# A change to a kernel

A Trainium2 kernel in Tile for eight cores. Each change is traced through the code before it is run; then its result is given, and at the end why.

## The inputs

From the reference program:

~~~python
kernel_name = 'mk_seq_preln_d1_jaxref_r8_008e20'
~~~

The reference program's inputs, by name, type and shape, before any split over the cores:

~~~text
L0_attn_x: bfloat16 [32, 256, 128]
L0_attn_W_in: bfloat16 [512, 128]
L0_attn_conv_w: bfloat16 [256, 1, 4]
L0_attn_conv_b: bfloat16 [256]
L0_attn_W_gate: bfloat16 [96, 256]
L0_attn_W_delta: bfloat16 [256, 64]
L0_attn_delta_bias: bfloat16 [256]
L0_attn_A_log: bfloat16 [256, 16]
L0_attn_D: bfloat16 [256]
L0_attn_W_out: bfloat16 [128, 256]
L0_ffn_gate_w: bfloat16 [8, 128]
L0_ffn_w_gate: bfloat16 [8, 128, 176]
L0_ffn_w_up: bfloat16 [8, 128, 176]
L0_ffn_w_down: bfloat16 [8, 176, 128]
L0_ffn_sw_gate: bfloat16 [128, 352]
L0_ffn_sw_up: bfloat16 [128, 352]
L0_ffn_sw_down: bfloat16 [352, 128]
~~~

## The kernel

This version passes the check below. Lines that stand in the diff are not repeated here, as marked.

~~~python
import numpy as np
import ml_dtypes
import concourse.bass as bass
from concourse import mybir
from concourse.kernels.custom_comms.mesh import tile_mesh_allgather_device
ALU = mybir.AluOpType
AF = mybir.ActivationFunctionType
BF = mybir.dt.bfloat16
F32 = mybir.dt.float32
AX = mybir.AxisListType.X
CORES = ("core_a", "core_b", "hbm")
GROUPS = [list(range(8))]
H2 = 2
NG = 2
S = 16
E = 8
FE = 176
NF = E * FE
NSH = 352
def input_shard_spec():
    return {"L0_attn_x": (CORES, None, None)}
def kernel(tc, ins, outs):
    nc = tc.nc
    out = outs[0][:, :, :]
    V, G, A, PE, SP = nc.vector, nc.gpsimd, nc.scalar, nc.tensor, nc.sync
    I = {k[3:]: v[(slice(None),) * len(v.shape)] for k, v in ins.items()}
    x_d = I["attn_x"]
    cst = np.zeros((128, 192), np.float32)
    cst[:, :128] = np.eye(128)
    cst[:, 128:] = np.tile(np.eye(64), (2, 1))
    cst_d = nc.inline_tensor(cst.astype(ml_dtypes.bfloat16), name="cst")
    with (
        tc.tile_pool(name="w", bufs=1) as wp,
        tc.tile_pool(name="act", bufs=1) as ap,
        tc.tile_pool(name="rot", bufs=2) as rp,
# ... lines 36 to 114 stand in the diff
            for b in range(nb):
                V.bn_stats(out=st[:, b, :], in_=src[:, b, :])
            for b in range(nb):
                V.bn_aggr(out=mv[:, b, :], in_=st[:, b, :])
            ve = rp.tile([128, nb], F32, name="ve")
            V.tensor_scalar(out=ve[:], in0=mv[:, :, 1], scalar1=1e-5, scalar2=None, op0=ALU.add)
            rs = rp.tile([128, nb], F32, name="rs")
            G.tensor_tensor(out=rs[:], in0=ve[:], in1=npow[:, :nb], op=ALU.pow)
            return mv, rs
        def normalise(dst, src, mv, rs, nb, eng):
            if eng is A:
                nm = rp.tile([128, nb], F32, name="nm")
                V.scalar_tensor_tensor(out=nm[:], in0=mv[:, :, 0], scalar=-1.0, in1=rs[:], op0=ALU.mult, op1=ALU.mult)
            for b in range(nb):
                if eng is A:
                    A.activation(dst[:, b, :], src[:, b, :], AF.Identity, scale=rs[:, b:b + 1], bias=nm[:, b:b + 1])
# ... lines 131 to 175 stand in the diff
        xrT = wp.tile([128, 4, 2, 128], BF, name="xrT")
        segs = []
        nsplit = 0
        for j in range(11):
            e0 = (128 * j) // FE
            e1 = (128 * j + 127) // FE
            if e0 == e1:
                segs.append([(e0, None)])
            else:
                segs.append([(e0, nsplit), (e1, nsplit + 1)])
                nsplit += 2
        wuz = wp.tile([128, nsplit, 128], BF, name="wuz")
        def prep_late():
            gs = wp.tile([8, 1], F32, name="gs")
            V.tensor_reduce(out=gs[:], in_=gw_[:], axis=AX, op=ALU.add)
            V.tensor_scalar(out=gs[:], in0=gs[:], scalar1=1.0 / 128, scalar2=None, op0=ALU.mult)
            gf = wp.tile([8, 128], F32, name="gf")
            V.tensor_scalar(out=gf[:], in0=gw_[:], scalar1=gs[:], scalar2=None, op0=ALU.subtract)
            gh = wp.tile([8, 2, 128], BF, name="gh")
            V.tensor_copy(out=gh[:, 0, :], in_=gf[:])
            V.tensor_tensor(out=gh[:, 1, :], in0=gf[:], in1=gh[:, 0, :], op=ALU.subtract)
            pt = mm_bank("pt1", BF, 1024)
            for a in range(2):
                PE.transpose(pt[:, a * 128:(a + 1) * 128], wo_[:, a * 128:(a + 1) * 128], ident)
            for i in range(2):
                PE.transpose(pt[:, 256 + 8 * i:264 + 8 * i], gh[:, i, :], ident[:8, :8])
            V.tensor_copy(out=wout[:], in_=pt[:, :256].rearrange("p (a h) -> p a h", a=2))
            V.tensor_copy(out=gwc[:], in_=pt[:, 256:272].rearrange("p (i e) -> p i e", i=2))
            pw = mm_bank("pw")
            for a in range(2):
                for i in range(2):
                    PE.matmul(pw[:, a * 8:a * 8 + 8], wo_[:, a * 128:(a + 1) * 128], gwc[:, i, :], start=(i == 0), stop=(i == 1))
            for a in range(2):
                V.tensor_copy(out=wog[:, a, 0, :], in_=pw[:, a * 8:a * 8 + 8])
                V.tensor_tensor(out=wog[:, a, 1, :], in0=pw[:, a * 8:a * 8 + 8], in1=wog[:, a, 0, :], op=ALU.subtract)
# ... lines 211 to 217 stand in the diff
                for e, z in segs[j]:
                    if z is not None:
# ... lines 220 to 330 stand in the diff
            g, q = divmod(n, 2)
            xb = px.tile([128, 2, 256], F32, name="xb", tag="x")
            for b in range(4):
                PE.matmul(xb[:].rearrange("p s (t b) -> p s b t", b=4)[:, :, b, :], duT[g][64 * q:64 * q + 64, b, a, :],
                          dgb[g][64 * q:64 * q + 64, b, 2 * sp:2 * sp + 2, :], start=True, stop=True)
            xbs[k] = xb
# ... lines 337 to 375 stand in the diff
                    for a in range(2):
# ... lines 377 to 408 stand in the diff
            V.tensor_reduce(out=zz[:, 0, :], in_=ex[:], axis=AX, op=ALU.add)
            V.tensor_reduce(out=zz[:, 1, :], in_=em[:], axis=AX, op=ALU.add)
            den = rp.tile([128, 2], F32, name="den")
            V.scalar_tensor_tensor(out=den[:], in0=zz[:, 0, :], scalar=1e-20, in1=zz[:, 1, :], op0=ALU.mult, op1=ALU.add)
            rd = rp.tile([128, 2], F32, name="rd")
            V.reciprocal(out=rd[:], in_=den[:])
            cm = rp.tile([128, 2, 8], BF, name="cm")
# ... lines 416 to 434 stand in the diff
                    o = pu[:, i * 256:(i + 1) * 256]
                    if j >= 11:
                        PE.matmul(o, wu[:, j * 128:(j + 1) * 128], xT[:], start=True, stop=True)
                    else:
# ... lines 439 to 448 stand in the diff
                        for c in range(2):
                            PE.matmul(pcb[:, (2 * i + c) * 128:(2 * i + c + 1) * 128],
# ... lines 451 to 493 stand in the diff
        def run(gen):
            for _ in gen:
# ... lines 496 to 533 stand in the diff
                    except StopIteration:
                        side.remove(gen)
            for gen in side:
                run(gen)
            run(stage_c(3, True))
~~~

## The check

Each version is built for the chip and then run in the instruction-level simulator with its race detector on. The run must end, and the outputs must be finite and agree with the reference within bounds. A version can fail by a data race, a semaphore race, a deadlock, NaN or inf, wrong values, a read of memory that it has not written, or a refusal by the build. The simulator fills memory that was never written with NaN and refuses most reads of bytes that still belong to an earlier tile. Tile gives a tile its slot at its first write; tiles of one tag take their slots in the order in which the code first writes them, while other ready work may be reordered; a deadlock over slots is found when the kernel is built.

## Change 1, to the kernel above

~~~diff
--- before.py
+++ after.py
@@ -36,79 +36,79 @@
         tc.tile_pool(name="dr", bufs=1, space=bass.MemoryType.DRAM) as dp,
         tc.tile_pool(name="psx", bufs=2, space=bass.MemoryType.PSUM) as px,
         tc.tile_pool(name="psm", bufs=4, space=bass.MemoryType.PSUM) as pm,
-        tc.tile_pool(name="psy", bufs=2, space=bass.MemoryType.PSUM) as py,
+        tc.tile_pool(name="psy", bufs=1, space=bass.MemoryType.PSUM) as py,
     ):
         def mm_bank(name, dt=F32, cols=512):
             return pm.tile([128, cols], dt, name=name, tag="mm")
+        ybank = [py.tile([128, 2, 256], F32, name=f"ybank{i}") for i in range(2)]
+        ycount = [0]
+        def y_half():
+            i = ycount[0]
+            ycount[0] += 1
+            return ybank[i % 2][:, (i // 2) % 2, :]
         xt = [wp.tile([128, 4, 128], BF, name=f"x{g}") for g in range(NG)]
-        def load_x(g):
-            for q in range(2):
-                SP.dma_start(out=xt[g][64 * q:64 * q + 64].rearrange("p b d -> p (b d)"),
-                             in_=x_d[2 * g + q].rearrange("(t b) d -> t (b d)", b=4))
-        load_x(0)
+        xgd = x_d.rearrange("n (t b) d -> (n t) (b d)", b=4)
         cs = wp.tile([128, 192], BF, name="cs")
-        A.dma_start(out=cs[:], in_=cst_d[:, :])
         ident = cs[:, :128]
         win = wp.tile([128, 4, 128], BF, name="win")
-        A.dma_start(out=win[:], in_=I["attn_W_in"].rearrange("(a p) d -> p a d", p=128))
         cw = wp.tile([128, 2, 4], BF, name="cw")
+        wg_ = wp.tile([96, 256], BF, name="wgate")
+        wd_ = wp.tile([128, 2, 64], BF, name="wdelta")
+        cols = wp.tile([128, 3, 2], BF, name="cols")
+        alog = wp.tile([128, 2, S], BF, name="alog")
+        SP.dma_start(out=xt[0][:].rearrange("p b d -> p (b d)"), in_=xgd[:128])
+        A.dma_start(out=cs[:], in_=cst_d[:, :])
+        SP.dma_start(out=win[:], in_=I["attn_W_in"].rearrange("(a p) d -> p a d", p=128))
         A.dma_start(out=cw[:], in_=I["attn_conv_w"].rearrange("(a p) o k -> p a (o k)", p=128))
-        wg_ = wp.tile([96, 256], BF, name="wgate")
+        SP.dma_start(out=xt[1][:].rearrange("p b d -> p (b d)"), in_=xgd[128:])
+        A.dma_start(out=cols[:, 0], in_=I["attn_conv_b"].rearrange("(a p) -> p a", p=128))
         SP.dma_start(out=wg_[:], in_=I["attn_W_gate"])
-        wd_ = wp.tile([128, 2, 64], BF, name="wdelta")
         SP.dma_start(out=wd_[:], in_=I["attn_W_delta"].rearrange("(a p) r -> p a r", p=128))
-        rows = wp.tile([1, 2, 256], BF, name="rows")
-        SP.dma_start(out=rows[:, 0, :], in_=I["attn_conv_b"].unsqueeze(0))
-        SP.dma_start(out=rows[:, 1, :], in_=I["attn_delta_bias"].unsqueeze(0))
-        alog = wp.tile([128, 2, S], BF, name="alog")
-        A.dma_start(out=alog[:], in_=I["attn_A_log"].rearrange("(a p) s -> p a s", p=128))
-        dsk = wp.tile([128, 2], BF, name="dsk")
-        A.dma_start(out=dsk[:], in_=I["attn_D"].rearrange("(a p) -> p a", p=128))
-        load_x(1)
+        SP.dma_start(out=cols[:, 1], in_=I["attn_delta_bias"].rearrange("(a p) -> p a", p=128))
+        SP.dma_start(out=alog[:], in_=I["attn_A_log"].rearrange("(a p) s -> p a s", p=128))
+        SP.dma_start(out=cols[:, 2], in_=I["attn_D"].rearrange("(a p) -> p a", p=128))
         wo_ = wp.tile([128, 256], BF, name="wout")
-        SP.dma_start(out=wo_[:], in_=I["attn_W_out"])
         gw_ = wp.tile([8, 128], BF, name="gw")
-        SP.dma_start(out=gw_[:], in_=I["ffn_gate_w"])
-        xr = []
-        for n in range(4):
-            t = wp.tile([128, 2, 128], BF, name=f"xr{n}")
-            SP.dma_start(out=t[:].rearrange("p c d -> p (c d)"), in_=x_d[n].rearrange("(t c) d -> t (c d)", c=2))
-            xr.append(t)
+        xr = wp.tile([128, 4, 2, 128], BF, name="xr")
         wg = wp.tile([128, 14 * 128], BF, name="wg")
         wu = wp.tile([128, 14 * 128], BF, name="wu")
         wdn = wp.tile([128, 14, 128], BF, name="wdn")
-        G.memset(wg[:, NF + NSH:], 0.0)
-        G.memset(wu[:, NF + NSH:], 0.0)
-        G.memset(wdn[96:, 13, :], 0.0)
-        SP.dma_start(out=wg[:, :NF].rearrange("d (e f) -> d e f", e=E),
-                     in_=I["ffn_w_gate"].rearrange("e d f -> d e f"))
-        SP.dma_start(out=wg[:, NF:NF + NSH], in_=I["ffn_sw_gate"])
-        SP.dma_start(out=wu[:, :NF].rearrange("d (e f) -> d e f", e=E),
-                     in_=I["ffn_w_up"].rearrange("e d f -> d e f"))
-        SP.dma_start(out=wu[:, NF:NF + NSH], in_=I["ffn_sw_up"])
-        SP.dma_start(out=wdn[:, :11, :], in_=I["ffn_w_down"].rearrange("e f d -> (e f) d")
-                     .rearrange("(j p) d -> p j d", p=128))
-        SP.dma_start(out=wdn[:, 11:13, :], in_=I["ffn_sw_down"][:256].rearrange("(j p) d -> p j d", p=128))
-        SP.dma_start(out=wdn[:96, 13, :], in_=I["ffn_sw_down"][256:])
+        def load_late():
+            SP.dma_start(out=wo_[:], in_=I["attn_W_out"])
+            SP.dma_start(out=gw_[:], in_=I["ffn_gate_w"])
+            SP.dma_start(out=xr[:].rearrange("p n c d -> p n (c d)"), in_=x_d.rearrange("n (t c) d -> t n (c d)", c=2))
+            SP.dma_start(out=wu[:, :NF].rearrange("d (e f) -> d e f", e=E),
+                         in_=I["ffn_w_up"].rearrange("e d f -> d e f"))
+            SP.dma_start(out=wu[:, NF:NF + NSH], in_=I["ffn_sw_up"])
+            SP.dma_start(out=wg[:, :NF].rearrange("d (e f) -> d e f", e=E),
+                         in_=I["ffn_w_gate"].rearrange("e d f -> d e f"))
+            SP.dma_start(out=wg[:, NF:NF + NSH], in_=I["ffn_sw_gate"])
+            SP.dma_start(out=wdn[:, :11, :], in_=I["ffn_w_down"].rearrange("e f d -> (e f) d")
+                         .rearrange("(j p) d -> p j d", p=128))
+            SP.dma_start(out=wdn[:, 11:13, :], in_=I["ffn_sw_down"][:256].rearrange("(j p) d -> p j d", p=128))
+            SP.dma_start(out=wdn[:96, 13, :], in_=I["ffn_sw_down"][256:])
         xnT = [ap.tile([128, 2, 259], BF, name=f"xnT{g}") for g in range(NG)]
-        u = [ap.tile([128, 2, 512], BF, name=f"u{g}") for g in range(NG)]
+        u = [ap.tile([128, 2, 2, 256], BF, name=f"u{g}") for g in range(NG)]
         so = [ap.tile([128, 2, 2, 256], BF, name=f"so{g}") for g in range(NG)]
-        dl = [ap.tile([128, 2, 512], BF, name=f"dl{g}") for g in range(NG)]
-        du = [ap.tile([128, 2, 512], BF, name=f"du{g}") for g in range(NG)]
+        dl = [ap.tile([128, 2, 2, 256], BF, name=f"dl{g}") for g in range(NG)]
+        du = [ap.tile([128, 2, 2, 256], BF, name=f"du{g}") for g in range(NG)]
         duT = [ap.tile([128, 4, 2, 128], BF, name=f"duT{g}") for g in range(NG)]
         dgb = [ap.tile([128, 4, S, 64], BF, name=f"dgb{g}") for g in range(NG)]
         cbc = [ap.tile([128, 2, S, 256], BF, name=f"cbc{g}") for g in range(NG)]
         yg = [ap.tile([128, 2, 256], BF, name=f"yg{n}") for n in range(4)]
-        for g in range(NG):
-            G.memset(xnT[g][:, :, 0:3], 0.0)
-        ones = wp.tile([1, 512], BF, name="ones")
-        V.memset(ones[:], 1.0)
+        NR = 5
+        fring = [ap.tile([128, 2, 2, 256], BF, name=f"fr{i}") for i in range(NR)]
+        f1 = [ap.tile([128, 2, 2, 256], BF, name=f"f1_{i}") for i in range(16)]
+        bT = [ap.tile([128, 4, S], BF, name=f"bT{g}") for g in range(NG)]
         npow = wp.tile([128, 4], F32, name="npow")
-        V.memset(npow[:], -0.5)
-        def nat(ap_):
-            return ap_.rearrange("p (b q t) -> p q b t", b=4, q=2)
-        def tim(ap_):
-            return ap_.rearrange("p q (t b) -> p q b t", b=4)
+        ebase = wp.tile([128, 32], F32, name="ebase")
+        colf = wp.tile([128, 3, 2], F32, name="colf")
+        wint = wp.tile([128, 4, 256], BF, name="wint")
+        wot = wp.tile([128, 2, 128], BF, name="wot")
+        wbc = wp.tile([128, 2, 32], BF, name="wbc")
+        wz = wp.tile([128, 2, 256], BF, name="wz")
+        nega = wp.tile([128, 2, S], F32, name="nega")
+        ddiag = wp.tile([128, 2, 128], BF, name="ddiag")
         def ln_stats(src, nb):
             st = rp.tile([128, nb, 6], F32, name="st")
             mv = rp.tile([128, nb, 2], F32, name="mv")
@@ -131,45 +131,6 @@
                 else:
                     V.tensor_scalar(out=dst[:, b, :], in0=src[:, b, :], scalar1=mv[:, b, 0:1], scalar2=rs[:, b:b + 1],
                                     op0=ALU.subtract, op1=ALU.mult)
-        wint = wp.tile([128, 4, 256], BF, name="wint")
-        wot = wp.tile([128, 2, 128], BF, name="wot")
-        wbc = wp.tile([128, 2, 32], BF, name="wbc")
-        wz = wp.tile([128, 2, 256], BF, name="wz")
-        nega = wp.tile([128, 2, S], F32, name="nega")
-        ddiag = wp.tile([128, 2, 128], BF, name="ddiag")
-        def prep_in():
-            cwf = wp.tile([128, 2, 4], F32, name="cwf")
-            V.tensor_copy(out=cwf[:], in_=cw[:])
-            for a in range(2):
-                ps = mm_bank("ps_wint")
-                dg = rp.tile([128, 4, 128], BF, name="dgk")
-                for k in range(4):
-                    V.tensor_scalar(out=dg[:, k, :], in0=ident, scalar1=cwf[:, a, k:k + 1], scalar2=None, op0=ALU.mult)
-                PE.matmul(ps[:], win[:, a, :], dg[:].rearrange("p k h -> p (k h)"), start=True, stop=True)
-                A.copy(wint[:, :, a * 128:(a + 1) * 128], ps[:].rearrange("p (k h) -> p k h", k=4))
-        def prep_gate():
-            pt2 = mm_bank("pt2", BF, 1024)
-            for a in range(2):
-                PE.transpose(pt2[:64, a * 128:(a + 1) * 128], wd_[:, a, :], ident)
-            for a in range(2):
-                PE.transpose(pt2[:, 256 + a * 96:256 + a * 96 + 96], wg_[:, a * 128:(a + 1) * 128], ident[:96, :96])
-            for a in range(2):
-                PE.transpose(pt2[:, 512 + a * 128:512 + (a + 1) * 128], win[:, 2 + a, :], ident)
-            wdt = wp.tile([64, 256], BF, name="wdt")
-            V.tensor_copy(out=wdt[:], in_=pt2[:64, :256])
-            V.tensor_copy(out=wbc[:], in_=pt2[:, 256:448].rearrange("p (a h) -> p a h", a=2)[:, :, 64:96])
-            V.tensor_copy(out=wot[:], in_=pt2[:, 512:768].rearrange("p (a h) -> p a h", a=2))
-            psd = mm_bank("psd")
-            for a in range(2):
-                PE.matmul(psd[:, a * 256:(a + 1) * 256], wg_[:64, a * 128:(a + 1) * 128], wdt[:], start=True, stop=True)
-            A.copy(wz[:], psd[:].rearrange("p (a h) -> p a h", a=2))
-            A.activation(nega[:], alog[:], AF.Exp)
-            V.tensor_scalar(out=nega[:], in0=nega[:], scalar1=-1.0, scalar2=None, op0=ALU.mult)
-        def prep_d():
-            dskf = wp.tile([128, 2], F32, name="dskf")
-            V.tensor_copy(out=dskf[:], in_=dsk[:])
-            for a in range(2):
-                V.tensor_scalar(out=ddiag[:, a, :], in0=ident, scalar1=dskf[:, a:a + 1], scalar2=None, op0=ALU.mult)
         wout = wp.tile([128, 2, 128], BF, name="woutT")
         gwc = wp.tile([128, 2, 8], BF, name="gwc")
         wog = wp.tile([128, 2, 2, 8], BF, name="wog")
@@ -211,7 +172,7 @@
             px_ = mm_bank("pxr", BF, 1024)
             for n in range(4):
                 for c in range(2):
-                    PE.transpose(px_[:, (2 * n + c) * 128:(2 * n + c + 1) * 128], xr[n][:, c, :], ident)
+                    PE.transpose(px_[:, (2 * n + c) * 128:(2 * n + c + 1) * 128], xr[:, n, c, :], ident)
             A.copy(xrT[:].rearrange("p n c t -> p (n c t)"), px_[:])
             G.memset(wuz[:], 0.0)
             for j in range(11):
@@ -220,111 +181,182 @@
                         lo = max(128 * j, e * FE)
                         hi = min(128 * j + 128, (e + 1) * FE)
                         G.tensor_copy(out=wuz[:, z, lo - 128 * j:hi - 128 * j], in_=wu[:, lo:hi])
-        def spread_b(eng, g, bT, s0, s1):
+        def spread_b(eng, g, s0, s1):
             n = s1 - s0
             for b in range(4):
                 eng.tensor_tensor(out=dgb[g][:, b, s0:s1],
                                   in0=cs[:, 128:].unsqueeze(1).broadcast_to([128, n, 64]),
-                                  in1=bT[:, b, s0:s1].unsqueeze(2).broadcast_to([128, n, 64]), op=ALU.mult)
-        def stage_a(g, hook=None):
-            mv, rs = ln_stats(xt[g], 4)
-            yield
-            if hook:
-                hook[0]()
-            xn = rp.tile([128, 4, 128], BF, name="xn")
-            normalise(xn, xt[g], mv, rs, 4, V)
-            yield
+                                  in1=bT[g][:, b, s0:s1].unsqueeze(2).broadcast_to([128, n, 64]), op=ALU.mult)
+        def quarter(t, b):
+            return t.rearrange("p q (t b) -> p b (q t)", b=4)[:, b, :]
+        def warm(n):
+            for _ in range(n):
+                PE.matmul(wps[0][:], zero[:, :128], zero[:], start=True, stop=True)
+        zero = wp.tile([128, 512], BF, name="zero")
+        wps = []
+        def input_stage():
+            V.memset(zero[:], 0.0)
+            V.memset(npow[:], -0.5)
+            dmy = rp.tile([128, 1], F32, name="dmy")
+            A.activation(dmy[:], zero[:, 0:1], AF.Silu)
+            wps.append(mm_bank("warm"))
+            warm(8)
+            G.memset(xnT[0][:, :, 0:3], 0.0)
+            G.memset(xnT[1][:, :, 0:3], 0.0)
+            G.memset(ebase[:], float(np.e))
+            cwf = rp.tile([128, 2, 4], F32, name="cwf")
+            mv0, rs0 = ln_stats(xt[0], 4)
+            V.tensor_copy(out=cwf[:], in_=cw[:])
+            dg = []
+            for a in range(2):
+                d_ = rp.tile([128, 4, 128], BF, name="dgk")
+                dg.append(d_)
+            for k in range(4):
+                V.tensor_scalar(out=dg[0][:, k, :], in0=ident, scalar1=cwf[:, 0, k:k + 1], scalar2=None, op0=ALU.mult)
+            G.tensor_copy(out=colf[:, 0], in_=cols[:, 0])
+            ps0 = mm_bank("ps_wint")
+            PE.matmul(ps0[:], win[:, 0, :], dg[0][:].rearrange("p k h -> p (k h)"), start=True, stop=True)
+            A.copy(wint[:, :, 0:128], ps0[:].rearrange("p (k h) -> p k h", k=4))
+            xn0 = rp.tile([128, 4, 128], BF, name="xn")
+            normalise(xn0, xt[0], mv0, rs0, 4, V)
+            pt2 = mm_bank("pt2", BF, 1024)
+            for a in range(2):
+                PE.transpose(pt2[:, 512 + a * 128:512 + (a + 1) * 128], win[:, 2 + a, :], ident)
             tp = mm_bank("tpx", BF, 1024)
             for b in range(4):
-                PE.transpose(tp[:, b * 128:(b + 1) * 128], xn[:, b, :], ident)
-            A.copy(tim(xnT[g][:, :, 3:]), nat(tp[:, :512]))
-            if hook:
-                hook[1]()
-            yield
-            pus = []
-            for a in range(2):
+                PE.transpose(tp[:, b * 128:(b + 1) * 128], xn0[:, b, :], ident)
+            A.copy(xnT[0][:, :, 3:].rearrange("p q (t b) -> p q b t", b=4),
+                   tp[:, :512].rearrange("p (b q t) -> p q b t", b=4, q=2))
+            for k in range(4):
+                V.tensor_scalar(out=dg[1][:, k, :], in0=ident, scalar1=cwf[:, 1, k:k + 1], scalar2=None, op0=ALU.mult)
+            ps1 = mm_bank("ps_wint")
+            PE.matmul(ps1[:], win[:, 1, :], dg[1][:].rearrange("p k h -> p (k h)"), start=True, stop=True)
+            V.tensor_copy(out=wint[:, :, 128:256], in_=ps1[:].rearrange("p (k h) -> p k h", k=4))
+            def conv(g, a):
                 pu = mm_bank("pu")
                 for k in range(4):
                     PE.matmul(pu[:], wint[:, k, a * 128:(a + 1) * 128], xnT[g][:, :, k:k + 256],
-                              start=(k == 0), stop=False)
-                PE.matmul(pu[:], rows[:, 0, a * 128:(a + 1) * 128], ones[:], start=False, stop=True)
-                pus.append(pu)
-                if g == 0:
-                    A.activation(nat(u[g][:, a]), tim(pu[:].rearrange("p (q t) -> p q t", q=2)), AF.Silu)
+                              start=(k == 0), stop=(k == 3))
+                A.activation(u[g][:, a].rearrange("p q t -> p (q t)"), pu[:], AF.Silu, bias=colf[:, 0, a:a + 1])
+            conv(0, 0)
+            for a in range(2):
+                PE.transpose(pt2[:64, a * 128:(a + 1) * 128], wd_[:, a, :], ident)
+            for a in range(2):
+                PE.transpose(pt2[:, 256 + a * 96:256 + a * 96 + 96], wg_[:, a * 128:(a + 1) * 128], ident[:96, :96])
+            wdt = wp.tile([64, 256], BF, name="wdt")
+            V.tensor_copy(out=wdt[:], in_=pt2[:64, :256])
+            V.tensor_copy(out=wbc[:], in_=pt2[:, 256:448].rearrange("p (a h) -> p a h", a=2)[:, :, 64:96])
+            V.tensor_copy(out=wot[:], in_=pt2[:, 512:768].rearrange("p (a h) -> p a h", a=2))
+            conv(0, 1)
+            psd = mm_bank("psd")
+            for a in range(2):
+                PE.matmul(psd[:, a * 256:(a + 1) * 256], wg_[:64, a * 128:(a + 1) * 128], wdt[:], start=True, stop=True)
+            V.tensor_copy(out=wz[:], in_=psd[:].rearrange("p (a h) -> p a h", a=2))
+            G.tensor_copy(out=colf[:, 1:], in_=cols[:, 1:])
+            alf = rp.tile([128, 2, S], F32, name="alf")
+            G.tensor_copy(out=alf[:], in_=alog[:])
+            G.tensor_tensor(out=alf[:].rearrange("p a s -> p (a s)"), in0=ebase[:], in1=alf[:].rearrange("p a s -> p (a s)"), op=ALU.pow)
+            G.tensor_scalar(out=nega[:], in0=alf[:], scalar1=-1.0, scalar2=0.0, op0=ALU.mult, op1=ALU.add)
+            mv1, rs1 = ln_stats(xt[1], 4)
+            pzs = {}
+            def delta(g):
+                for m in range(2):
+                    pz = px.tile([128, 512], F32, name="pz", tag="x")
+                    for a in range(2):
+                        PE.matmul(pz[:], wz[:, a, m * 128:(m + 1) * 128], u[g][:, a].rearrange("p q t -> p (q t)"),
+                                  start=(a == 0), stop=(a == 1))
+                    pzs[g, m] = pz
+            def bc(g):
+                pb = mm_bank("pb")
+                for b in range(4):
+                    for a in range(2):
+                        PE.matmul(pb[:, b * S:(b + 1) * S], quarter(u[g][:, a], b), wbc[:, a, :16],
+                                  start=(a == 0), stop=(a == 1))
+                V.tensor_copy(out=bT[g][:], in_=pb[:, :64].rearrange("p (b s) -> p b s", b=4))
+                pc = mm_bank("pc")
+                for a in range(2):
+                    PE.matmul(pc[:S, :], wbc[:, a, 16:32], u[g][:, a].rearrange("p q t -> p (q t)"), start=(a == 0), stop=(a == 1))
+                csb = rp.tile([S, 2, 256], BF, name="csb")
+                V.tensor_copy(out=csb[:], in_=pc[:S, :].rearrange("p (q t) -> p q t", q=2))
+                cdr = dp.tile([2, S, 256], BF, name=f"cdr{g}")
+                SP.dma_start(out=cdr[:, :, :].rearrange("q s t -> s q t"), in_=csb[:])
+                for i in range(4):
+                    for q in range(2):
+                        SP.dma_start(out=cbc[g][:, q, 4 * i:4 * i + 4],
+                                     in_=cdr[q, 4 * i:4 * i + 4].unsqueeze(0).broadcast_to([128, 4, 256]))
+            def outgate(g):
+                for a in range(2):
+                    po = mm_bank("po")
+                    PE.matmul(po[:], wot[:, a, :], xnT[g][:, :, 3:], start=True, stop=True)
+                    A.activation(so[g][:, a].rearrange("p q t -> p (q t)"), po[:], AF.Silu)
+            delta(0)
+            outgate(0)
+            bc(0)
+            xn1 = rp.tile([128, 4, 128], BF, name="xn")
+            normalise(xn1, xt[1], mv1, rs1, 4, V)
+            for b in range(4):
+                PE.transpose(tp[:, 512 + b * 128:512 + (b + 1) * 128], xn1[:, b, :], ident)
+            A.copy(xnT[1][:, :, 3:].rearrange("p q (t b) -> p q b t", b=4),
+                   tp[:, 512:].rearrange("p (b q t) -> p q b t", b=4, q=2))
+            conv(1, 0)
+            conv(1, 1)
+            outgate(1)
+            spread_b(V, 0, 0, 4)
+            spread_b(G, 0, 8, 12)
+            spread_b(G, 0, 12, 16)
+            def softplus(g):
+                for m in range(2):
+                    A.activation(dl[g][:, m].rearrange("p q t -> p (q t)"), pzs[g, m][:], AF.Softplus, bias=colf[:, 1, m:m + 1])
+            softplus(0)
+            delta(1)
+            bc(1)
+            softplus(1)
+            for m in range(2):
+                V.tensor_tensor(out=du[0][:, m], in0=dl[0][:, m], in1=u[0][:, m], op=ALU.mult)
+            spread_b(V, 0, 4, 8)
+            transpose_du(0)
+            for i in range(NR):
+                G.memset(fring[i][:, :, :, 0:1], 0.0)
+            for i in range(16):
+                G.memset(f1[i][:, :, :, 0:1], 0.0)
+            for a in range(2):
+                V.tensor_scalar(out=ddiag[:, a, :], in0=ident, scalar1=colf[:, 2, a:a + 1], scalar2=None, op0=ALU.mult)
+        def transpose_du(g):
+            for a in range(2):
+                td = mm_bank("td", BF, 1024)
+                for b in range(4):
+                    PE.transpose(td[:, b * 128:(b + 1) * 128], quarter(du[g][:, a], b), ident)
+                V.tensor_copy(out=duT[g][:, :, a, :], in_=td[:, :512].rearrange("p (b h) -> p b h", b=4))
+        def fill():
+            for m in range(2):
+                V.tensor_tensor(out=du[1][:, m], in0=dl[1][:, m], in1=u[1][:, m], op=ALU.mult)
+                yield
+            for s0 in range(0, 16, 2):
+                spread_b(V if s0 % 4 == 0 else G, 1, s0, s0 + 2)
+                yield
+            transpose_du(1)
             yield
-            pos = []
-            for a in range(2):
-                po = mm_bank("po")
-                PE.matmul(po[:], wot[:, a, :], xnT[g][:, :, 3:], start=True, stop=True)
-                pos.append(po)
-            while g == 1 and ready["burst"] is False:
-                yield
-            for a in range(2):
-                if g == 1:
-                    A.activation(nat(u[g][:, a]), tim(pus[a][:].rearrange("p (q t) -> p q t", q=2)), AF.Silu)
-            for a in range(2):
-                A.activation(so[g][:, a], pos[a][:].rearrange("p (q t) -> p q t", q=2), AF.Silu)
-            yield
-            pzs = []
-            for m in range(2):
-                pz = mm_bank("pz")
-                for a in range(2):
-                    PE.matmul(pz[:], wz[:, a, m * 128:(m + 1) * 128], u[g][:, a], start=(a == 0), stop=False)
-                PE.matmul(pz[:], rows[:, 1, m * 128:(m + 1) * 128], ones[:], start=False, stop=True)
-                pzs.append(pz)
-                A.activation(dl[g][:, m], pz[:], AF.Softplus)
-            pb = mm_bank("pb")
-            for b in range(4):
-                for a in range(2):
-                    PE.matmul(pb[:, b * S:(b + 1) * S], u[g][:, a, b * 128:(b + 1) * 128], wbc[:, a, :16],
-                              start=(a == 0), stop=(a == 1))
-            bT = rp.tile([128, 4, S], BF, name="bT")
-            V.tensor_copy(out=bT[:], in_=pb[:, :64].rearrange("p (b s) -> p b s", b=4))
-            if g == 0:
-                for s0 in (4, 8, 12):
-                    spread_b(G, g, bT, s0, s0 + 4)
-                spread_b(V, g, bT, 0, 4)
-            pc = mm_bank("pc")
-            for a in range(2):
-                PE.matmul(pc[:S, :], wbc[:, a, 16:32], u[g][:, a], start=(a == 0), stop=(a == 1))
-            csb = rp.tile([S, 2, 256], BF, name="csb")
-            A.copy(tim(csb[:]), nat(pc[:S, :]))
-            cdr = dp.tile([2, S, 256], BF, name=f"cdr{g}")
-            SP.dma_start(out=cdr[:, :, :].rearrange("q s t -> s q t"), in_=csb[:])
-            for q in range(2):
-                SP.dma_start(out=cbc[g][:, q], in_=cdr[q].unsqueeze(0).broadcast_to([128, S, 256]))
-            yield
-            for m in range(2):
-                V.tensor_tensor(out=du[g][:, m], in0=dl[g][:, m], in1=u[g][:, m], op=ALU.mult)
-            yield
-            td = mm_bank("td", BF, 1024)
-            for a in range(2):
-                for b in range(4):
-                    PE.transpose(td[:, (a * 4 + b) * 128:(a * 4 + b + 1) * 128], du[g][:, a, b * 128:(b + 1) * 128], ident)
-                (V if g == 0 else A_).tensor_copy(out=duT[g][:, :, a, :], in_=td[:, a * 512:(a + 1) * 512].rearrange("p (b h) -> p b h", b=4))
-            if g == 1:
-                for s0 in range(0, 16, 2):
-                    yield
-                    spread_b(G, g, bT, s0, s0 + 2)
-        class A_:
-            @staticmethod
-            def tensor_copy(out, in_):
-                A.copy(out, in_)
+            G.memset(wg[:, NF + NSH:], 0.0)
+            G.memset(wu[:, NF + NSH:], 0.0)
+            G.memset(wdn[96:, 13, :], 0.0)
+            load_late()
+            for _ in range(10):
+                yield
+            prep_late()
         fs = {}
-        ready = {"burst": False}
-        def exps():
-            for g in range(NG):
-                for a in range(2):
-                    for s4 in range(S // 4):
-                        f = rp.tile([128, 2, 4, 256], BF, name="f", bufs=12)
-                        fs[g, a, s4] = f
-                        for s in range(4):
-                            A.activation(tim(f[:, :, s, :]), nat(dl[g][:, a]), AF.Exp,
-                                         scale=nega[:, a, 4 * s4 + s:4 * s4 + s + 1])
-                            if s == 3:
-                                V.memset(f[:, :, :, 0:1], 0.0)
-                            yield
-        chunks = [(n, a, sp) for n in range(4) for a in range(2) for sp in range(8)]
+        def exps(g):
+            for a in range(2):
+                for sp in range(8):
+                    i = a * 8 + sp
+                    f = fring[i % NR] if g == 0 else f1[i]
+                    for s in range(2):
+                        A.activation(f[:, :, s, 1:], dl[g][:, a, :, 1:], AF.Exp,
+                                     scale=nega[:, a, 2 * sp + s:2 * sp + s + 1])
+                        fs[g, a, sp] = f
+                        yield
+        chunks = [(n, a, sp) for a in range(2) for sp in range(8) for n in range(2)]
+        chunks += [(n, a, sp) for n in (2, 3) for a in range(2) for sp in range(8)]
+        K = len(chunks)
         xbs, chs, yps = {}, {}, {}
         def emit_x(k):
             n, a, sp = chunks[k]
@@ -337,39 +369,40 @@
         def emit_scan(k):
             n, a, sp = chunks[k]
             g, q = divmod(n, 2)
-            hs = rp.tile([128, 2, 256], BF, name="hs", bufs=3)
+            hs = rp.tile([128, 2, 256], BF, name="hs", bufs=4)
             V.tensor_tensor_scan(out=hs[:].rearrange("p s t -> p (s t)"),
-                                 data0=fs[g, a, sp // 2][:, q, 2 * (sp % 2):2 * (sp % 2) + 2].rearrange("p s t -> p (s t)"),
+                                 data0=fs[g, a, sp][:, q].rearrange("p s t -> p (s t)"),
                                  data1=xbs.pop(k)[:].rearrange("p s t -> p (s t)"),
                                  initial=0.0, op0=ALU.mult, op1=ALU.add)
             ch = rp.tile([128, 2, 256], BF, name="ch", bufs=4)
-            G.tensor_tensor(out=ch[:], in0=hs[:], in1=cbc[g][:, q, 2 * sp:2 * sp + 2], op=ALU.mult)
+            (V if k >= K - 2 else G).tensor_tensor(out=ch[:], in0=hs[:], in1=cbc[g][:, q, 2 * sp:2 * sp + 2], op=ALU.mult)
             chs[k] = ch
         def emit_y(k):
             n, a, sp = chunks[k]
+            g, q = divmod(n, 2)
             if sp == 0:
-                yps[n, a] = py.tile([128, 256], F32, name="yp", tag="y")
+                yps[n, a] = y_half()
+                PE.matmul(yps[n, a], ddiag[:, a, :], u[g][:, a, q, :], start=True, stop=False)
             ch = chs.pop(k)
             for s in range(2):
-                PE.matmul(yps[n, a][:], ident, ch[:, s, :], start=(sp == 0 and s == 0), stop=False)
-            if sp == 7:
-                g, q = divmod(n, 2)
-                PE.matmul(yps[n, a][:].rearrange("p (t b) -> p b t", b=4), ddiag[:, a, :], nat(u[g][:, a])[:, q],
-                          start=False, stop=True)
+                PE.matmul(yps[n, a], ident, ch[:, s, :], start=False, stop=(sp == 7 and s == 1))
         def emit_yg(k):
             n, a, sp = chunks[k]
             if sp == 7:
                 g, q = divmod(n, 2)
-                V.tensor_tensor(out=yg[n][:, a], in0=yps.pop((n, a))[:], in1=so[g][:, a, q], op=ALU.mult)
+                V.tensor_tensor(out=yg[n][:, a], in0=yps.pop((n, a)), in1=so[g][:, a, q], op=ALU.mult)
         def stage_c(n, fast):
             ygc = yg[n][:].rearrange("p a (t c) -> p a c t", c=2)
+            every = rp.tile([128, 8, 256], BF, name="every", bufs=2)
+            def project(dst, stop):
+                for c in range(2):
+                    for a in range(2):
+                        PE.matmul(dst[:, c, :], ygc[:, a, c, :], wout[:, a, :], start=(a == 0), stop=False)
+                    PE.matmul(dst[:, c, :], ident, xr[:, n, c, :], start=False, stop=stop)
             pp = mm_bank("p1")
             p1 = pp[:, :256].rearrange("p (b d) -> p b d", b=2)
             pl = pp[:, 256:272]
-            for c in range(2):
-                for a in range(2):
-                    PE.matmul(p1[:, c, :], ygc[:, a, c, :], wout[:, a, :], start=(a == 0), stop=False)
-                PE.matmul(p1[:, c, :], ident, xr[n][:, c, :], start=False, stop=True)
+            project(p1, True)
             for c in range(2):
                 k = 0
                 for i in range(2):
@@ -377,32 +410,40 @@
                         PE.matmul(pl[:, c * 8:c * 8 + 8], ygc[:, a, c, :], wog[:, a, i, :], start=(k == 0), stop=False)
                         k += 1
                     PE.matmul(pl[:, c * 8:c * 8 + 8], xrT[:, n, c, :], gwc[:, i, :], start=False, stop=(i == 1))
-            yield
-            x1 = rp.tile([128, 2, 128], F32, name="x1")
-            A.copy(x1[:], p1)
             lr = rp.tile([128, 2, 8], F32, name="lr")
-            V.tensor_copy(out=lr[:], in_=pl.rearrange("p (b e) -> p b e", b=2))
+            if fast:
+                x1 = p1
+            else:
+                x1 = rp.tile([128, 2, 128], F32, name="x1")
+                A.copy(x1[:], p1)
+                A.copy(lr[:], pl.rearrange("p (b e) -> p b e", b=2))
             yield
             mv, rs = ln_stats(x1, 2)
+            if fast:
+                V.tensor_copy(out=lr[:], in_=pl.rearrange("p (b e) -> p b e", b=2))
             mx = rp.tile([128, 2, 8], F32, name="mx")
             for b in range(2):
                 V.max(out=mx[:, b, :], in_=lr[:, b, :])
+            ls = rp.tile([128, 2, 8], F32, name="ls")
+            V.tensor_tensor(out=ls[:], in0=lr[:], in1=mx[:, :, 0:1].broadcast_to([128, 2, 8]), op=ALU.subtract)
             mk = rp.tile([128, 2, 8], F32, name="mk")
             V.tensor_tensor(out=mk[:], in0=lr[:], in1=mx[:, :, 1:2].broadcast_to([128, 2, 8]), op=ALU.is_ge)
-            ls = rp.tile([128, 2, 8], F32, name="ls")
-            V.tensor_tensor(out=ls[:], in0=lr[:], in1=mx[:, :, 0:1].broadcast_to([128, 2, 8]), op=ALU.subtract)
             yield
+            ex = rp.tile([128, 2, 8], F32, name="ex")
+            V.tensor_tensor(out=ls[:], in0=ls[:], in1=rs[:].unsqueeze(2).broadcast_to([128, 2, 8]), op=ALU.mult)
+            G.tensor_tensor(out=ex[:].rearrange("p b e -> p (b e)"), in0=ebase[:, :16],
+                            in1=ls[:].rearrange("p b e -> p (b e)"), op=ALU.pow)
             xn = rp.tile([128, 2, 128], BF, name="xn2")
             normalise(xn, x1, mv, rs, 2, V if fast else A)
-            ex = rp.tile([128, 2, 8], F32, name="ex")
-            for c in range(2):
-                A.activation(ex[:, c, :], ls[:, c, :], AF.Exp, scale=rs[:, c:c + 1])
             yield
             tp = mm_bank("tp2", BF, 1024)
             for b in range(2):
                 PE.transpose(tp[:, b * 128:(b + 1) * 128], xn[:, b, :], ident)
             xT = rp.tile([128, 256], BF, name="xT")
-            (V if fast else A_).tensor_copy(out=xT[:], in_=tp[:, :256])
+            if fast:
+                V.tensor_copy(out=xT[:], in_=tp[:, :256])
+            else:
+                A.copy(xT[:], tp[:, :256])
             em = rp.tile([128, 2, 8], F32, name="em")
             V.tensor_tensor(out=em[:], in0=mk[:], in1=ex[:], op=ALU.mult)
             zz = rp.tile([128, 2, 2], F32, name="zz")
@@ -416,19 +457,19 @@
             V.scalar_tensor_tensor(out=cm[:], in0=em[:], scalar=2.5, in1=rd[:].unsqueeze(2).broadcast_to([128, 2, 8]),
                                    op0=ALU.mult, op1=ALU.mult)
             yield
-            order = (6, 0, 1, 2, 3, 4, 5)
-            sgs = {}
+            sgs, ups = {}, {}
+            xc = rp.tile([128, 8, 256], BF, name="xc", bufs=1)
+            hT = rp.tile([128, 14, 256], BF, name="hT")
+            pd = y_half().rearrange("p (c d) -> p c d", c=2)
             def gate(jp):
                 pg = mm_bank("pg")
                 for i in range(2):
                     j = 2 * jp + i
                     PE.matmul(pg[:, i * 256:(i + 1) * 256], wg[:, j * 128:(j + 1) * 128], xT[:], start=True, stop=True)
-                sg = rp.tile([128, 512], BF, name="sg", bufs=7)
+                sg = rp.tile([128, 512], BF, name="sg", bufs=6)
                 A.activation(sg[:], pg[:], AF.Silu)
                 sgs[jp] = sg
-            xc = rp.tile([128, 8, 256], BF, name="xc", bufs=1)
-            hT = rp.tile([128, 14, 256], BF, name="hT")
-            def up(jp):
+            def up(jp, evac):
                 pu = mm_bank("pup")
                 for i in range(2):
                     j = 2 * jp + i
@@ -439,10 +480,21 @@
                         for z_, (e, z) in enumerate(segs[j]):
                             w = wu[:, j * 128:(j + 1) * 128] if z is None else wuz[:, z, :]
                             PE.matmul(o, w, xc[:, e, :], start=(z_ == 0), stop=(z_ == len(segs[j]) - 1))
-                V.tensor_tensor(out=hT[:, 2 * jp:2 * jp + 2, :].rearrange("p j t -> p (j t)"), in0=sgs[jp][:], in1=pu[:], op=ALU.mult)
+                if evac:
+                    us = rp.tile([128, 512], BF, name="us", bufs=3)
+                    A.copy(us[:], pu[:])
+                    pu = us
+                ups[jp] = pu
+            def glu(jp):
+                V.tensor_tensor(out=hT[:, 2 * jp:2 * jp + 2, :].rearrange("p j t -> p (j t)"), in0=sgs.pop(jp)[:], in1=ups.pop(jp)[:], op=ALU.mult)
+            def down(jp, c):
+                for i in range(2):
+                    j = 2 * jp + i
+                    PE.matmul(pd[:, c, :], hT[:, j, c * 128:(c + 1) * 128], wdn[:, j, :], start=False, stop=(j == 11))
             if fast:
                 gate(6)
                 gate(0)
+                project(pd, False)
                 for e in range(0, E, 2):
                     pcb = mm_bank("pcb")
                     for i in range(2):
@@ -451,43 +503,60 @@
                                       cm[:, c, e + i:e + i + 1].broadcast_to([128, 128]), ident, start=True, stop=True)
                     V.tensor_tensor(out=xc[:, e:e + 2, :], in0=xT[:].unsqueeze(1).broadcast_to([128, 2, 256]),
                                     in1=pcb[:].rearrange("p (e t) -> p e t", e=2), op=ALU.mult)
-                up(6)
-                for i in range(6):
-                    if i < 5:
-                        gate(i + 1)
-                    up(i)
+                up(6, False)
+                glu(6)
+                for jp in range(6):
+                    if jp < 5:
+                        gate(jp + 1)
+                    up(jp, False)
+                    glu(jp)
             else:
                 tcm = mm_bank("tcm", BF, 1024)
                 for c in range(2):
                     PE.transpose(tcm[:8, c * 128:(c + 1) * 128], cm[:, c, :], ident)
                 cmT = rp.tile([8, 256], BF, name="cmT")
-                V.tensor_copy(out=cmT[:], in_=tcm[:8, :256])
+                A.copy(cmT[:], tcm[:8, :256])
                 cmd = dp.tile([8, 256], BF, name=f"cmd{n}")
                 SP.dma_start(out=cmd[:], in_=cmT[:])
                 cmb = rp.tile([128, 8, 256], BF, name="cmb", bufs=1)
                 SP.dma_start(out=cmb[:], in_=cmd[:, :].unsqueeze(0).broadcast_to([128, 8, 256]))
-                for jp in order[:4]:
-                    gate(jp)
-                yield
-                for jp in order[4:]:
-                    gate(jp)
-                yield
-                up(6)
-                yield
-                yield
-                V.tensor_tensor(out=xc[:], in0=xT[:].unsqueeze(1).broadcast_to([128, 8, 256]), in1=cmb[:], op=ALU.mult)
+                gate(6)
+                yield
+                project(pd, False)
+                up(6, True)
+                yield
+                gate(0)
+                glu(6)
+                yield
+                gate(1)
+                for e in (2, 4, 6):
+                    G.tensor_tensor(out=xc[:, e:e + 1], in0=xT[:].unsqueeze(1), in1=cmb[:, e:e + 1], op=ALU.mult)
+                for e0, e1 in ((0, 2), (3, 4), (5, 6), (7, 8)):
+                    V.tensor_tensor(out=xc[:, e0:e1], in0=xT[:].unsqueeze(1).broadcast_to([128, e1 - e0, 256]),
+                                    in1=cmb[:, e0:e1], op=ALU.mult)
+                yield
+                prev = [6]
                 for jp in range(6):
+                    up(jp, True)
+                    if jp < 4:
+                        gate(jp + 2)
+                    if jp:
+                        glu(jp - 1)
+                    if jp == 0 or jp >= 2:
+                        for c in range(2):
+                            down(6 if jp == 0 else jp - 2, c)
                     yield
-                    up(jp)
-                yield
-            pd = py.tile([128, 2, 128], F32, name="pd", tag="y")
+                glu(5)
+                for c in range(2):
+                    down(4, c)
+                yield
+            res = rp.tile([128, 2, 128], BF, name="res")
             for c in range(2):
-                for j in (12, 13, 0, 1, 2, 3, 4, 5, 6, 7, 8, 9, 10, 11):
-                    PE.matmul(pd[:, c, :], hT[:, j, c * 128:(c + 1) * 128], wdn[:, j, :], start=(j == 12), stop=(j == 11))
-            yield
-            res = rp.tile([128, 2, 128], BF, name="res")
-            V.tensor_tensor(out=res[:], in0=pd[:], in1=x1[:], op=ALU.add)
-            every = rp.tile([128, 8, 256], BF, name="every", bufs=1)
+                if fast:
+                    for jp in (6, 0, 1, 2, 3, 4):
+                        down(jp, c)
+                down(5, c)
+            A.copy(res[:], pd)
             tile_mesh_allgather_device(tc, every[:], res[:].rearrange("p c d -> p (c d)"), "R p f -> S p R f",
                                        replica_groups=GROUPS)
             SP.dma_start(out=out.rearrange("(r n) (t c) d -> n t r (c d)", n=4, c=2)[n], in_=every[:])
@@ -496,38 +565,27 @@
                 pass
         ET = mybir.EngineType
         with tc.manual_schedule(engines={ET.DVE, ET.Activation, ET.PE, ET.Pool}):
-            run(stage_a(0, hook=(prep_in, prep_gate)))
-            prep_d()
-            ex_it = exps()
-            for _ in range(4):
-                next(ex_it)
+            input_stage()
+            ex0, ex1 = exps(0), exps(1)
+            def step(gen, n):
+                for _ in range(n):
+                    next(gen, None)
+            step(ex0, 4)
             emit_x(0)
             side = []
-            starts = {1: [stage_a(1)], 19: [stage_c(0, False)], 35: [stage_c(1, False)], 51: [stage_c(2, False)]}
-            done = 4
-            K = len(chunks)
+            starts = {1: [fill()], 35: [stage_c(0, False)], 37: [stage_c(1, False)], 51: [stage_c(2, False)]}
             for k in range(K + 3):
-                if k == 4:
-                    prep_late()
                 if k + 1 < K:
                     emit_x(k + 1)
-                if done < 32:
-                    want = min(32, 4 + 3 * (k + 1))
-                else:
-                    if not ready["burst"]:
-                        ready["burst"] = True
-                    want = 32 if k < 16 else min(64, 32 + 2 * (k - 15))
-                while done < want:
-                    next(ex_it)
-                    done += 1
+                step(ex0, 1)
+                step(ex1, 1)
                 if k < K:
                     emit_scan(k)
                 if 2 <= k < K + 2:
                     emit_y(k - 2)
                 if k >= 3:
                     emit_yg(k - 3)
-                for gen in starts.get(k, ()):
-                    side.append(gen)
+                side += starts.get(k, [])
                 for gen in list(side):
                     try:
                         next(gen)
~~~

### Trace

1. Hunks in order.
- Pools and loads: `psy` drops to bufs=1, with two named banks `ybank0` and `ybank1`. `y_half()` hands out bank i%2, half (i//2)%2. Loads are merged or moved into `load_late`. `rows`, `ones`, `nat` and `tim` go. `fring` (5), `f1` (16), `bT`, `ebase`, `colf` and the prepared weights arrive.
- The old prep functions go; `xr` becomes one tile.
- `stage_a` becomes `input_stage`, `fill`, `transpose_du` and per-group `exps`. Chunk order becomes interleaved for n=0,1.
- Scan, y and yg: `fs` is indexed by sp, `hs` has bufs=4, y groups live in halves and open with `ddiag`.
- `stage_c`: pow replaces Exp, `pd` is a y half, `project(pd, False)` seeds it, `down` uses `start=False`, `up` can evacuate to `us`.
- Driver: starts become fill at 1, stage_c(0) at 35, stage_c(1) at 37, stage_c(2) at 51.

2. New names and their writers. `zero`, `npow` and `ebase` are memset inside `input_stage` before their reads. `colf[:, 0]` is copied from `cols` before `conv(0, 0)`, and `colf[:, 1:]` before softplus. `cs`, `win` and `cw` are loaded before use. Column 0 of each `fring` and `f1` tile is memset at the end of `input_stage`, and `exps` writes only `1:`, so the scan reads written bytes. `xr` and the FFN weights come from `load_late()` in `fill`, whose calls precede `prep_late()`. Fill takes 2 + 8 + 1 + 10 yields, so prep_late falls near k = 22, before 35. No unwritten read appears.

3. Operand legality. The Pool additions work on SBUF: `ebase`, `alf`, `ls`, `ex`, `xc`, `cmb`. The Trainium skill's PSUM page bars Pool from PSUM, and no new `G.` line names a PSUM tile. The narrower `colf` copies go to SBUF. Nothing refuses.

4. Do the "x" slots close in `input_stage`? `delta(0)` writes two pz tiles and fills both px slots. `softplus(0)` reads them before `delta(1)` writes, and `softplus(1)` comes before `emit_x(0)`. This closes in code order.

5. Do the four "mm" slots close? Order: warm, ps_wint, pt2, tpx, ps_wint, pu, pu, psd, and so on. `tp` stays live until xn1 is transposed, holding one slot. The slots come from a free pool, so three remain. ps1 takes warm's slot, conv(0,0) takes ps0's, and conv(0,1) takes ps1's after its copy into `wint`. After that, each of psd, po, pb and pc finds a drained tile. This is satisfied.

6. Do `fring` tiles wrap safely? Group 0 writes tile i%5 with two activations per sp, one per loop trip after four in advance. Chunks for n=0,1 advance one sp every two trips, so at k=0 the exps are at sp 2 and chunk 0 reads sp 0. Tile 5 (slot 0) is written around k=6, while sp 0 was read at k=0 and k=1. The margin holds.

7. Where do the y groups land? (0,0) i=0 is bank 0 half 0; (1,0) is bank 1 half 0; (0,1) and (1,1) are the second halves, opened at k=18 and k=19 after (0,0) and (1,0) stop. These are sequential within each bank, so a start flag harms no open sum.

8. The stage_c generators overlap from k=37. Is the seeded `pd` kept? stage_c(0) yields at 35, 36, 37, 38; at k=39 it runs `pd = y_half()`. Chunk 32, (2,0), took i=4 at k=34, so pd is i=5: bank 1 half 0. At k=40 `project(pd, False)` runs c=0 with `start=(a == 0)`, then c=1 with the same start. The Trainium skill's PSUM page says a first matmul clears the written bits of the whole 2 KiB bank. The c=1 start therefore clears the bits of c=0, and the first `down(6, 0)` with `start=False` overwrites the projection and residual. In addition, at k=42 (2,1) takes i=7, bank 1 half 1, and its `ddiag` start clears the bank again before down(6) at k=43. So both columns lose their seed.

9. Now the single-slot tiles under overlap. `xc = rp.tile([128, 8, 256], BF, name="xc", bufs=1)` and `cmb` with bufs=1 stand in `stage_c`. Before, the starts 19, 35, 51 were 16 trips apart; now 35 and 37 are two apart. stage_c(0): k=39 gate(6); 40 project and up(6); 41 gate(0); 42 gate(1) and the xc writes; 43 to 48 `up(jp, True)` for jp 0 to 5, reading `xc`; 49 glu(5); 50 res. stage_c(1) runs two trips behind, so it writes its `cmb` at 41 and its own `xc` at k=44.

10. Is cmb harmful? The SP DMA of stage_c(1) at k=41 waits for the xc multiplies of stage_c(0) at k=42, which depend on loads issued earlier on SP and on `xT`, copied at k=38. It closes with a delay.

11. Is xc harmful? At k=44 the second generator's `G.tensor_tensor(out=xc[:, e:e + 1], ...)` and `V.tensor_tensor(out=xc[:, e0:e1], ...)` need the only xc slot. The first xc is read last by `up(5, True)` at k=48, so the slot frees only after that PE work.

12. Can PE reach k=48 while V stands at k=44? All four compute engines sit inside `tc.manual_schedule(engines={...})`, and the code is a hand-ordered pipeline, so each is taken to keep code order. At k=44 scan(44) was issued before the side generators. At k=45 PE runs `emit_x(46)`, which takes the slot of xb 44, already scanned. At k=46 `emit_x(47)` needs the slot of xb 45, read by `emit_scan(45)` on V at k=45, which is queued behind the blocked xc write. PE therefore stops at k=46 with up(3), up(4) and up(5) of stage_c(0) behind it.

13. The circle: V's xc write at 44 waits for PE's up(5) at 48; PE at 46 waits for V's scan(45); scan(45) follows the xc write. Pool stands at the same write, so `ch` for chunk 45 is also behind it. No other engine frees the slot, since Activation only evacuates `us` and `sg`. If the schedule were free to move scans ahead of the waiting write, this circle would open, and step 8 would be met instead.

14. Remaining places. `hT` has bufs=2 for two live generators, and stage_c(2) starts at 51 after stage_c(0) ends at 50. `sg` with bufs=6 holds at most three live tiles per generator. The k=50 start of (3,0) in bank 0 half 0 also clears the written bits under the partial sums of stage_c(1)'s pd in bank 0 half 1, one more fault of the step 8 kind.

15. Weighing: the overlap of stage_c(0) and stage_c(1) over the single `xc` slot is a cycle that is met when the kernel is built, before any value exists. The cleared written bits come second. The unprinted meaning of `manual_schedule` is the only doubt over their order. The forecast is a deadlock over the xc slot, with wrong values as the runner-up.

Verdict before the run: it deadlocks (chance of passing: 5 in 100).

### Result

The version deadlocked.

~~~text
concourse.bass_interp.DeadlockException: Deadlock detected!
Tile xc_1268 (needed by I-1380, InstTensorTensor from kernel.py::533) is waiting for a slot of tag 'xc' (without tag= or offset=, a tile's tag is its name) of pool 'rot' (bufs=1); all of that tag's slots are held by xc_1189.
If the tiles on a line above must be live at the same time, raise bufs= for their tag or give some of them another tag.
Core 0, ins I-1381, InstTensorTensor from kernel.py::533 deadlocked waiting for instruction I-1380, InstTensorTensor from kernel.py::533 to start in instruction I-1381
Core 0, ins I-1382, InstTensorTensor from kernel.py::533 deadlocked waiting for instruction I-1381, InstTensorTensor from kernel.py::533 to start in instruction I-1382
Core 0, ins I-1384, InstTensorTensor from kernel.py::535 deadlocked waiting for instruction I-1383, InstTensorTensor from kernel.py::535 to start in instruction I-1384
Core 0, ins I-1385, InstTensorTensor from kernel.py::535 deadlocked waiting for instruction I-1384, InstTensorTensor from kernel.py::535 to start in instruction I-1385
Core 0, ins I-1393, InstTensorScalarPtr from kernel.py::373 deadlocked waiting for instruction I-1386, InstTensorTensor from kernel.py::535 to start in instruction I-1393
Core 0, ins I-1395, InstTensorTensor from kernel.py::378 deadlocked waiting for instruction I-1393, InstTensorScalarPtr from kernel.py::373 to complete in instruction I-1395
Core 0, ins I-1395, InstTensorTensor from kernel.py::378 deadlocked waiting for instruction I-1382, InstTensorTensor from kernel.py::533 to start in instruction I-1395
Core 0, ins I-1410, InstTensorTensor from kernel.py::489 deadlocked waiting for instruction I-1393, InstTensorScalarPtr from kernel.py::373 to start in instruction I-1410
Core 0, ins I-1416, InstMatmult from kernels/tile
~~~

## Trying a fix

Steps 11 to 13 hold: I-1380 at line 533, stage_c(1)'s Pool multiply, waits for xc_1189's only slot; I-1393 is the scan behind it. Starting stage_c(1) at 43 puts that write at 50, past up(5) at 48. Step 8's seed needs zeroed pd without start flags. Message cut.

~~~diff
--- before.py
+++ after.py
@@ -398,5 +398,5 @@
                 for c in range(2):
                     for a in range(2):
-                        PE.matmul(dst[:, c, :], ygc[:, a, c, :], wout[:, a, :], start=(a == 0), stop=False)
+                        PE.matmul(dst[:, c, :], ygc[:, a, c, :], wout[:, a, :], start=(stop and a == 0), stop=False)
                     PE.matmul(dst[:, c, :], ident, xr[:, n, c, :], start=False, stop=stop)
             pp = mm_bank("p1")
@@ -462,4 +462,5 @@
             hT = rp.tile([128, 14, 256], BF, name="hT")
             pd = y_half().rearrange("p (c d) -> p c d", c=2)
+            V.memset(pd, 0.0)
             def gate(jp):
                 pg = mm_bank("pg")
@@ -574,5 +575,5 @@
             emit_x(0)
             side = []
-            starts = {1: [fill()], 35: [stage_c(0, False)], 37: [stage_c(1, False)], 51: [stage_c(2, False)]}
+            starts = {1: [fill()], 35: [stage_c(0, False)], 43: [stage_c(1, False)], 51: [stage_c(2, False)]}
             for k in range(K + 3):
                 if k + 1 < K:
~~~

The xc tiles are written at 42, 50 and 58 and last read at 48, 56 and 64, so one slot serves without more SBUF, which a second 4 KiB buffer might not find. From trip 39 on, y_half alternates: every pd falls in bank 1, the later y groups in bank 0. Zeroed pd halves with no start are right whether their bits are set or clear. Remaining risks are the simulator's view of memset plus accumulation, and faults further on. Chance of passing: 80 in 100.

The patched version stopped with an error in the simulator.

~~~text
concourse.bass_interp.WorkerFailure: Worker process crashed during simulation: 1 (exit code 1), 2 (exit code 1), 3 (exit code 1), 4 (exit code 1), 5 (exit code 1), 6 (exit code 1), 7 (exit code 1), 8 (exit code 1)
Worker 1 raised RuntimeError: I-1176: start=False matmul into ybank1_115 outside an open accumulation group in that PSUM bank (none started, already stopped, or the data belongs to another group): missing start=True?
(The other workers' errors are in this exception's `raised`, and on stderr.)
~~~

### A second try, on top of the first

The xc deadlock is gone, but the first patch fell short: the simulator refuses the memset idiom. I-1176, on worker 1, is a start=False matmul into ybank1, where the first pd lies and where y group (1,1) had already stopped. So pd needs a real open group. Two starts, for c=0 and c=1, would clear each other's bits, and the group must meet no other start in its bank. The first down(6, c) of each stage_c(n, False) comes at trips 43, 51 and 59, and res is copied at 50, 58 and 66. Seeding pd only then keeps these groups apart and puts them all in bank 0, while (2,1), (3,0) and (3,1) take bank 1. Zero matmuls over the whole half can open and close each group. The y readout moves ahead of the next start.

~~~diff
--- before.py
+++ after.py
@@ -461,6 +461,9 @@
             xc = rp.tile([128, 8, 256], BF, name="xc", bufs=1)
             hT = rp.tile([128, 14, 256], BF, name="hT")
-            pd = y_half().rearrange("p (c d) -> p c d", c=2)
-            V.memset(pd, 0.0)
+            half = []
+            def seed():
+                half.append(y_half())
+                PE.matmul(half[0], zero[:, :128], zero[:, :256], start=True, stop=False)
+                project(half[0].rearrange("p (c d) -> p c d", c=2), False)
             def gate(jp):
                 pg = mm_bank("pg")
@@ -492,9 +495,9 @@
                 for i in range(2):
                     j = 2 * jp + i
-                    PE.matmul(pd[:, c, :], hT[:, j, c * 128:(c + 1) * 128], wdn[:, j, :], start=False, stop=(j == 11))
+                    PE.matmul(half[0][:, c * 128:(c + 1) * 128], hT[:, j, c * 128:(c + 1) * 128], wdn[:, j, :], start=False, stop=False)
             if fast:
                 gate(6)
                 gate(0)
-                project(pd, False)
+                seed()
                 for e in range(0, E, 2):
                     pcb = mm_bank("pcb")
@@ -524,5 +527,4 @@
                 gate(6)
                 yield
-                project(pd, False)
                 up(6, True)
                 yield
@@ -538,4 +540,5 @@
                 yield
                 prev = [6]
+                seed()
                 for jp in range(6):
                     up(jp, True)
@@ -558,5 +561,6 @@
                         down(jp, c)
                 down(5, c)
-            A.copy(res[:], pd)
+            PE.matmul(half[0], zero[:, :128], zero[:, :256], start=False, stop=True)
+            A.copy(res[:].rearrange("p c d -> p (c d)"), half[0])
             tile_mesh_allgather_device(tc, every[:], res[:].rearrange("p c d -> p (c d)"), "R p f -> S p R f",
                                        replica_groups=GROUPS)
@@ -583,8 +587,8 @@
                 if k < K:
                     emit_scan(k)
+                if k >= 3:
+                    emit_yg(k - 3)
                 if 2 <= k < K + 2:
                     emit_y(k - 2)
-                if k >= 3:
-                    emit_yg(k - 3)
                 side += starts.get(k, [])
                 for gen in list(side):
~~~

Each pd now has one start and one stop over its full half, so every start=False write falls in its own open group and adds to zero or to the partial sum. Calls 4 to 11 of y_half reuse each half only after its last read, and no two open groups share a bank. The added matmuls contribute exact zeros. What is left is a stricter rule on writes to parts of a group, or numeric bounds never yet reached. Chance of passing: 84 in 100.

The patched version passed the check.

The run confirms the cure in the check; the patched version was not run on a chip. It gives up six trips of overlap: `stage_c(1)` starts at 43, still earlier than a 16-trip spacing. No run tested the `emit_yg` swap alone. "Steps 11 to 13 hold" is too wide: PE stops at k=45. I-1393 waits for I-1386, the vector multiply. Of "would clear each other's bits", only the c=1 start clears c=0's.

## Why change 1 failed

The deciding rule comes from the code and the message: one `xc` slot, two live tiles, ordered engines. By code order PE at k=45 passes `stage_c(0)`'s up(2) and reaches `stage_c(1)`'s up(0), which reads the unwritten `xc`; the up calls that would free the slot stand behind it. Start 39 alone would not help: the write falls at 46, still before 48.

In the kernel before the change the starts stood 16 trips apart: writes at offset 9, last read at 15, next write at 25.

The second fault lies in the start flags of `pd`. By the Trainium skill's PSUM page a start clears the written bits of the whole bank in the quadrants written, so no other group there may still have sums to add. Before the change each `pd` was a tile of its own, and its column sums ran one after the other. The check adds a rule for matmuls written as these are: with start=False one needs an open group in its bank, so the memset half is refused here, though that page allows zeros without start on trn2.

On a chip. The build stops while the instructions are being ordered, so no program exists and nothing reaches a chip.

The trace in hindsight. The forecast was right. Steps 9 and 11 decided it: one `xc` slot, second write at 44, last read at 48. Step 12, "PE therefore stops at k=46", is false, so step 13's "PE at 46 waits for V's scan(45)" is not the closing link, and moving scans ahead alone would not open the circle. Step 14's "at most three live tiles per generator" is false: at jp=1 gate(3) precedes glu(0), so four. Step 12 guessed that `manual_schedule` keeps code order; the message's chains support it. Step 8's cleared seed never ran with the change's own flags: the first try had already altered them, and its error came from the missing start. The patched version seeds each `pd` inside one open group that meets no other start in its bank.

To carry over. When generators that share a bufs=1 tag are started closer together, compare the second one's write trip with the first one's last read trip, and check whether the ordered engines can reach that read. Do the same for PSUM groups that share a bank and a quadrant of partitions: no other group's start may fall between a group's first and last matmul.
